# A change to a kernel

A Trainium2 kernel in raw Bass. Each change is traced through the code before it is run; then its result is given, and at the end why.

## The inputs

From the reference program:

~~~python
kernel_name = 'mk_gnn_ffn_d2_gnn_r8_d41df2'
~~~

The reference program's inputs, by name, type and shape:

~~~text
x: float32 [6250, 256]
src: int32 [100000]
dst: int32 [100000]
edge_weight: float32 [100000]
L0_gnn_W0: float32 [256, 256]
L0_gnn_as0: float32 [4, 64]
L0_gnn_ad0: float32 [4, 64]
L0_gnn_b0: float32 [256]
L0_gnn_W1: float32 [256, 256]
L0_gnn_as1: float32 [4, 64]
L0_gnn_ad1: float32 [4, 64]
L0_gnn_b1: float32 [256]
L0_gnn_W2: float32 [256, 256]
L0_gnn_as2: float32 [4, 64]
L0_gnn_ad2: float32 [4, 64]
L0_gnn_b2: float32 [256]
L0_ffn_Wr: float32 [256, 8]
L0_ffn_W1s: float32 [256, 1024]
L0_ffn_b1s: float32 [1024]
L0_ffn_W2s: float32 [1024, 256]
L0_ffn_b2s: float32 [256]
L0_ffn_W1p: float32 [8, 256, 1024]
L0_ffn_b1p: float32 [8, 1024]
L0_ffn_W2p: float32 [8, 1024, 256]
L0_ffn_b2p: float32 [8, 256]
L1_gnn_W1: float32 [256, 256]
L1_gnn_b1: float32 [256]
L1_gnn_W2: float32 [256, 256]
L1_gnn_b2: float32 [256]
L1_ffn_sW1: float32 [256, 256]
L1_ffn_sb1: float32 [256]
L1_ffn_sW2: float32 [256, 128]
L1_ffn_sb2: float32 [128]
L1_ffn_sW3: float32 [128, 256]
L1_ffn_sb3: float32 [256]
L1_ffn_eW1: float32 [4, 256, 128]
L1_ffn_eb1: float32 [4, 128]
L1_ffn_eW2: float32 [4, 128, 64]
L1_ffn_eb2: float32 [4, 64]
L1_ffn_eW3: float32 [4, 64, 256]
L1_ffn_eb3: float32 [4, 256]
L1_ffn_gW: float32 [256, 4]
L1_ffn_gb: float32 [4]
~~~

## The kernel

This version passes the check below. Parts that the changes do not touch are left out, as marked.

~~~python
from contextlib import ExitStack
import numpy as np
import concourse.bass as bass
from concourse import mybir
F32 = mybir.dt.float32
I32 = mybir.dt.int32
U32 = mybir.dt.uint32
BF16 = mybir.dt.bfloat16
ALU = mybir.AluOpType
ACT = mybir.ActivationFunctionType
AX = mybir.AxisListType
P = 128
D = 256
NN = 6250
NE = 100000
NT = -(-NN // P)
NP = NT * P
EC = -(-NE // P)
EP = EC * P
H = 4
# ... lines 21 to 30 left out
GB = W * GP
NG = -(-EC // GB)
# ... lines 33 to 38 left out
SLOTS = 2 * GB
# ... lines 40 to 44 left out
AW = D + 2 * H
HB = H * GB
TB = NG * GB
UT = 7
NB = NT // UT
CH = UT * P // 2
assert UT * NB == NT and CH <= 512
E0, F0 = 8, 1024
E1 = 4
FILL = 13
GS = 2 * P
SHG = -(-NP // GS)
MAXG = SHG + 2 * NP // GS + E0
# ... lines 58 to 63 left out
class Stage(ExitStack):
    def __init__(self, kit):
        super().__init__()
        self.kit, self.sems = kit, []
    def sb(self, name, shape, dt=F32):
        self.kit.n += 1
        return self.enter_context(self.kit.nc.sbuf_tensor(f"{name}_{self.kit.n}", shape, dt))
    def ps(self, name, shape, dt=F32):
        self.kit.n += 1
        n = int(np.prod(shape[1:]))
        whole = self.enter_context(self.kit.nc.psum_tensor(f"{name}_{self.kit.n}", [P, -(-n // 512) * 512], dt))
# ... lines 75 to 79 left out
    def sem(self, name):
        self.kit.n += 1
        if not self.sems:
            self.callback(self.zero_sems)
        s = self.kit.nc.alloc_semaphore(f"{name}_{self.kit.n}")
        self.sems.append(s)
        return s
    def pool_sem(self, name):
        self.kit.n += 1
        return self.kit.nc.alloc_semaphore(f"{name}_{self.kit.n}")
# ... lines 90 to 93 left out
            def _(pool):
                for s in self.sems:
                    pool.sem_clear(s)
        for s in self.sems:
            nc.release_semaphore(s)
class Chain:
    def __init__(self, eng, sem):
        self.eng, self.sem, self.n = eng, sem, 0
    def link(self, ins):
        self.n += 1
        ins.then_inc(self.sem, 1)
        self.eng.wait_ge(self.sem, self.n)
def ds(start, size=1):
    return bass.ds(start, size)
def constants(nc, kit, c):
    with kit.stage() as st:
        zeroed = st.sem("zeroed")
        made = st.sem("made")
        counted = st.sem("counted")
# ... lines 113 to 115 left out
            def _(pool):
                nc.gpsimd.memset(c.ident[:, :], 0.0).then_inc(zeroed, 1)
                nc.gpsimd.memset(c.ones[:, :], 1.0).then_inc(made, 1)
                pool.wait_ge(zeroed, 1)
                nc.gpsimd.affine_select(out=c.ident[:, :], in_=c.ident[:, :], compare_op=ALU.not_equal,
                                        fill=1.0, base=0, pattern=[[-1, P]], channel_multiplier=1
                                        ).then_inc(made, 1)
                nc.gpsimd.iota(iota_i[:, :], pattern=[[1, P + 1]], base=0, channel_multiplier=0
                               ).then_inc(counted, 1)
            @block.vector
            def _(dve):
                dve.wait_ge(counted, 1)
                nc.vector.tensor_copy(c.iota[:, :], iota_i[:, :]).then_inc(made, 1)
def step_tables(nc, kit, c, a):
    with kit.stage() as st:
        sb, ps, sem = st.sb, st.ps, st.sem
# ... lines 132 to 161 left out
        zsp = sb("zsp", [P, EC * 8])
# ... lines 163 to 171 left out
        loaded = sem("loaded")
        dve_own = sem("dve_own")
        numbered = sem("numbered")
        table = sem("table")
        filled = sem("filled")
        counted = sem("counted")
        summed = sem("summed")
        chosen = sem("chosen")
        fetched = st.pool_sem("fetched")
# ... lines 181 to 188 left out
        answered = st.pool_sem("answered")
        with nc.Block() as block:
            @block.sync
            def _(sp):
                sp.dma_start(dst_i[:, :], a["dst"][1:1 + EP].rearrange("(p j) -> p j", p=P)).then_inc(loaded, 16)
                sp.dma_start(prev_i[:, :], a["dst"][0:EP].rearrange("(p j) -> p j", p=P)).then_inc(loaded, 16)
                sp.dma_start(next_i[:, :], a["dst"][2:2 + EP].rearrange("(p j) -> p j", p=P)).then_inc(loaded, 16)
                e = a["dst"][1:1 + EP].rearrange("(t q) -> t q", q=P)
                sp.dma_start(c.t_dst[0:EC, :], e).then_inc(table, 16)
                sp.dma_start(last_i[:, :], e[:, P - 1:P].rearrange("t o -> o t"), allow_slow_non_contiguous=True
                             ).then_inc(ends_in, 16)
                sp.wait_ge(numbered, 2)
                sp.dma_start(c.t_dst[EC:TROWS, :], c.far_i[0:TROWS - EC, :]).then_inc(table, 16)
                sp.wait_ge(cleared, 2)
                full, tail = ROWC * P * P, ROWR * P
                for rows, of in ((rows_i, a["src"]), (rows_w, a["edge_weight"])):
                    sp.dma_start(rows[:, 0:ROWC, :], of[0:full].rearrange("(k p q) -> p k q", p=P, q=P)
                                 ).then_inc(lined, 16)
                    sp.dma_start(rows[0:ROWR, ROWC, :], of[full:full + tail].rearrange("(p q) -> p q", q=P)
                                 ).then_inc(lined, 16)
                sp.wait_ge(numbered, 3)
                sp.dma_start(c.spread.rearrange("(p j) c -> p (j c)", p=P), zsp[:, 0:EC * H]).then_inc(filled, 16)
                width = FILL * D
# ... lines 212 to 221 stand in the diff
                nc.gpsimd.iota(c.far_i[:, :], pattern=[[0, P]], base=FAR, channel_multiplier=0).then_inc(numbered, 1)
                nc.gpsimd.memset(zsp[:, :], 0.0).then_inc(numbered, 1)
                pool.wait_ge(asked, 1)
                pool.wait_ge(table, 2 * 16)
                pool.indirect_dma_start(found_i[:, :], None, c.t_dst,
                                        bass.IndirectOffsetOnAxis(ap=sought_i[:, 0:1], axis=0)).then_inc(answered, 16)
                pool.wait_ge(chosen, 1)
                for k in range(GC):
                    at = bass.IndirectOffsetOnAxis(ap=te_i[:, k:k + 1], axis=0)
                    pool.indirect_dma_start(rows_d[:, k, :], None, c.t_dst, at).then_inc(fetched, 16)
            @block.vector
            def _(dve):
# ... lines 234 to 239 left out
                dve.wait_ge(numbered, 2)
# ... lines 241 to 248 left out
                dve.wait_ge(loaded, 48)
# ... lines 250 to 339 left out
            def _(act):
                act.wait_ge(ends_put, 1)
                for j in range(2):
                    nc.scalar.activation(c.last[:, j * (EC // 2):(j + 1) * (EC // 2)], plast[:, j, 0:EC // 2], ACT.Copy
                                         ).then_inc(ends_kept, 1)
# ... lines 345 to 369 left out
    return pool.indirect_dma_start(c.spread, bass.IndirectOffsetOnAxis(ap=c.first_edge[:, t:t + 1], axis=0),
                                   c.logit[:, t, H:2 * H], None, bounds_check=EP - 1, oob_is_err=False)
def norm_stage(nc, kit, c, a, X, add, outs, want, route=None):
    project, turn = want == "project", want != "rows"
    with kit.stage() as st:
        sb, ps, sem = st.sb, st.ps, st.sem
        xin = sb("xin", [P, 2 * UT, D]) if add == "input" else None
        xs = sb("xs", [P, UT, D]) if turn else None
        stats = sb("stats", [P, UT, 6])
        mv = sb("mv", [P, UT, 2])
        rstd, std = sb("rstd", [P, UT, 1]), sb("std", [P, UT, 1])
        eps = sb("eps", [P, 1])
        varied = sem("varied")
        rooted = sem("rooted")
        pT = [ps(f"pT{k}", [P, 2, P]) for k in range(2)] if turn else None
        loaded = st.pool_sem("loaded")
        read = sem("read")
        own = sem("own")
        summed = sem("summed")
        normed = sem("normed")
# ... lines 390 to 392 left out
        stored = sem("stored")
        passed = [sem(f"passed{k}") for k in range(4)]
# ... lines 395 to 404 left out
        with nc.Block() as block:
            if project:
                @block.gpsimd
                def _(pool):
                    def scatter(i):
                        for k in range(UT):
                            pool.wait_ge(hkept, i * UT + (k + 1 + UT))
                            first_terms(pool, c, i * UT + k).then_inc(spread, 16)
# ... lines 413 to 425 left out
                def _(pool):
                    with pool.Fori(0, NB) as i:
                        pool.wait_ge(read, i + 1)
                        pool.sem_inc(passed[3], 1)
                        pool.dma_start(xin[:, ds((i & 1) * UT, UT), :], a["x"][ds(i * (UT * P), UT * P), :].rearrange(
                            "(k p) d -> p k d", p=P)).then_inc(loaded, 16)
                        pool.wait_ge(loaded, (i + 1) * 16)
                        pool.sem_inc(passed[3], 1)
            if want in ("rows", "both"):
                @block.sync
                def _(sp):
                    with sp.Fori(0, NB) as i:
                        if want == "rows":
                            sp.wait_ge(normed, (i + 1) * UT)
                        else:
                            sp.wait_ge(rowed, i + 2)
                        sp.dma_start(outs["rows"][ds(i * (UT * P), UT * P), :].rearrange("(k p) d -> p k d", p=P),
                                     outs["rows_sb"][:, ds(i * UT, UT), :]).then_inc(stored, 16)
                    sp.wait_ge(stored, 16 * NB)
            elif project:
                @block.sync
                def _(sp):
                    for k in range(UT):
                        sp.sem_inc(hstored[k], 16)
                    with sp.Fori(0, NB) as i:
                        for k in range(UT):
                            sp.wait_ge(hkept, i * UT + (k + 1 + UT))
                            r = ds((i * UT + k) * P, P)
                            sp.dma_start(outs["rows"][r, :], hs[:, k, 0:RW]).then_inc(hstored[k], 16)
                    for k in range(UT):
                        sp.wait_ge(hstored[k], 16 * NB + 16)
            @block.vector
            def _(dve):
# ... lines 459 to 461 left out
                with dve.Fori(0, NB) as i:
                    o = i * 3
                    tiles = ds(i * UT, UT)
# ... lines 465 to 593 left out
def block_tables(nc, kit, c, a):
    L = len(c.wps)
    with kit.stage() as st:
        sb, ps, sem = st.sb, st.ps, st.sem
        far = sb("far", [2, TB * P - EP])
        none = sb("none", [H, TB * P - EP])
        cut = sb("cut", [1, 2, NG, 1])
# ... lines 601 to 603 left out
        filled, stored, cuts, loaded = sem("filled"), sem("stored"), sem("cuts"), sem("loaded")
# ... lines 605 to 608 left out
        pa = ps("pa", [P, L, 2, 2 * H])
        w_loaded = [sem(f"w_loaded{l}") for l in range(L)]
        clear, w_turned, w_kept, prod, done = sem("clear"), sem("w_turned"), sem("w_kept"), sem("prod"), sem("done")
# ... lines 612 to 620 left out
        own, asked, placed, shifted = sem("own"), sem("asked"), sem("placed"), sem("shifted")
# ... lines 622 to 659 left out
            def _(pool):
                for i in range(NB):
                    pool.wait_ge(asked, i + 1)
                    for t in range(i * UT, (i + 1) * UT):
                        pool.indirect_dma_start(found_i[:, t, :], None, c.t_dst,
                                                bass.IndirectOffsetOnAxis(ap=block_i[:, t:t + 1], axis=0)
                                                ).then_inc(answered[i], 16)
# ... lines 667 to 741 left out
def attention_pass(nc, kit, c, table, accs):
    OWN = -(-EC * H // AW)
    with kit.stage() as st:
        sb, ps, sem = st.sb, st.ps, st.sem
        rows = sb("rows", [P, SLOTS, AW])
        hot = [sb(f"hot{j}", [P, 2, P]) for j in range(2)]
        ix = sb("ix", [P, 2, GB], I32)
        zero = sb("zero", [1, AW], BF16)
        terms = sb("terms", [P, H, GB])
        x, up, top = sb("x", [HB, P]), sb("up", [HB, P]), sb("top", [HB, P])
# ... lines 752 to 755 left out
        run = sb("run", [1, 2, 2, HB])
# ... lines 757 to 772 left out
        link = sem("link")
        re_read, filled, wrote, got = sem("re_read"), sem("filled"), sem("wrote"), sem("got")
        at_end, rows_in, rows_out, brought = sem("at_end"), sem("rows_in"), sem("rows_out"), sem("brought")
# ... lines 776 to 779 left out
        own = free[:, 0:EC * H].rearrange("p (j h) -> p j h", h=H)
# ... lines 781 to 786 left out
        passed = [sem(f"passed{k}") for k in range(4)]
        LINKS = 13
# ... lines 789 to 796 left out
            def _(sp):
                sp.dma_start(own, c.spread.rearrange("(p j) c -> p j c", p=P)).then_inc(re_read, 16)
                sp.wait_ge(filled, 1)
                sp.dma_start(c.d_rows[:, 0:EP].rearrange("h (p j) -> p h j", p=P), node).then_inc(wrote, 16)
                sp.wait_ge(wrote, 16)
                for h in range(H):
                    sp.dma_start(c.dT[h * GB:(h + 1) * GB, :, :],
                                 c.d_rows[h, :].rearrange("(m b q) -> b m q", b=GB, q=P)).then_inc(got, 16)
                with sp.Fori(0, NG // 2) as i:
                    for h in range(2):
                        m = i * 2 + h
                        sp.wait_ge(carried, m + 1)
                        sp.dma_start(run[0:1, h, :, :], c.pass_d[ds(m), :, :]).then_inc(run_in[h], 16)
# ... lines 810 to 1051 left out
def edge_pass(nc, kit, c, table, accs):
    with kit.stage() as st:
        sb, ps, sem = st.sb, st.ps, st.sem
        rows = sb("rows", [P, SLOTS, D])
        hot = [sb(f"hot{j}", [P, 2, P]) for j in range(2)]
        ix = sb("ix", [P, 2, GB], I32)
        zero = sb("zero", [1, D], BF16)
# ... lines 1059 to 1063 left out
        saved, added = sem("saved"), sem("added")
# ... lines 1065 to 1072 left out
        passed = [sem(f"passed{k}") for k in range(4)]
# ... lines 1074 to 1077 left out
        with nc.Block() as block:
# ... lines 1079 to 1154 left out
            def _(act):
                with act.Fori(0, NG) as m:
                    low, high = tiles_of(act, m)
                    act.wait_ge(saved, m + 1)
                    with act.Fori(low, high) as n:
                        u = m + n
                        act.wait_ge(summed, u + 1)
                        nc.scalar.activation(accs[:, ds(n), 0:D].rearrange("p o d -> p (o d)"),
                                             acc[:, ds(u & 1), 0:D].rearrange("p o d -> p (o d)"), ACT.Copy
                                             ).then_inc(kept, 1)
            @block.tensor
            def _(pe):
# ... lines 1167 to 1170 left out
                with pe.Fori(0, NG // 2) as i:
                    for h in range(2):
                        m = i * 2 + h
                        tiles = tiles_of(pe, m)
# ... lines 1175 to 1196 left out
def attention_end(nc, kit, c, table, accs, outs):
    project = "sbuf" not in outs
    with kit.stage() as st:
        sb, ps, sem = st.sb, st.ps, st.sem
# ... lines 1201 to 1209 left out
        loaded = [sem(f"loaded{i}") for i in range(NB)]
        stored = [sem(f"stored{k}") for k in range(UT)]
        own, fin_made, turned = sem("own"), sem("fin_made"), sem("turned")
# ... lines 1213 to 1215 left out
        passed = [sem(f"passed{k}") for k in range(4)]
        def ring2(k):
            return UT + max(k - 1, 0)
        with nc.Block() as block:
            if project:
                @block.gpsimd
                def _(pool):
                    for t in range(NT):
                        pool.wait_ge(hkept, t + 1 + UT)
                        first_terms(pool, c, t).then_inc(spread, 16)
                    pool.wait_ge(spread, 16 * NT)
            @block.vector
            def _(dve):
# ... lines 1229 to 1249 left out
                for i in range(NB):
                    o = i * 3 + links
                    tiles = slice(i * UT, (i + 1) * UT)
# ... lines 1253 to 1263 left out
                    for k in range(UT):
                        t = slice(i * UT + k, i * UT + k + 1)
                        bias = c.gbias[:, :].rearrange("p (o d) -> p o d", o=1)
# ... lines 1267 to 1273 left out
                def _(sp):
                    for i in range(NB):
                        sp.dma_start(own_row[:, i * UT:(i + 1) * UT, :], table[i * (UT * P):(i + 1) * (UT * P), 0:D]
                                     .rearrange("(k p) d -> p k d", p=P)).then_inc(loaded[i], 16)
                    for i in range(NB):
                        sp.wait_ge(loaded[i], 16)
                @block.scalar
                def _(act):
                    act.wait_ge(differed, 1)
                    nc.scalar.activation(part[:, :, :, :], gone[:, :, :, :], ACT.Exp).then_inc(exped, 1)
# ... lines 1284 to 1342 left out
def mix_end(nc, kit, c, acc, table, outs):
    with kit.stage() as st:
        sb, ps, sem = st.sb, st.ps, st.sem
# ... lines 1346 to 1352 left out
        prod, hkept, made, squared = sem("prod"), sem("hkept"), sem("made"), sem("squared")
# ... lines 1354 to 1356 left out
            def _(sp):
                for i in range(NB):
                    sp.dma_start(outs["sbuf"][:, i * UT:(i + 1) * UT, :],
                                 table[i * UT * P:(i + 1) * UT * P, :].rearrange("(k p) d -> p k d", p=P)
                                 ).then_inc(emb_in, 16)
                    sp.wait_ge(emb_in, (i + 1) * 16)
# ... lines 1363 to 1424 left out
def router(nc, kit, c, pG, E, gbias, at_f, w1, w2, gate):
    with kit.stage() as st:
        sb, ps, sem = st.sb, st.ps, st.sem
# ... lines 1428 to 1434 left out
        own, asked, given = sem("own"), sem("asked"), sem("given")
        with nc.Block() as block:
            @block.vector
            def _(dve):
# ... lines 1439 to 1475 left out
                iota = c.iota[:, 0:E].rearrange("p (o e) -> p o e", o=1).to_broadcast([P, NT, E])
# ... lines 1477 to 1483 left out
            def _(act):
                act.wait_ge(asked, 1)
                nc.scalar.activation(ex[:, :, :], ex[:, :, :], ACT.Exp).then_inc(given, 1)
                act.wait_ge(asked, 2)
                nc.scalar.activation(dd[:, :, :], dd[:, :, :], ACT.Exp).then_inc(given, 1)
                if gbias is not None:
                    act.wait_ge(asked, 3)
                    nc.scalar.activation(w2[:, :, :], w2[:, :, :], ACT.Exp).then_inc(given, 1)
def assign_slots(nc, kit, c, pick, slot_i, group_i):
    with kit.stage() as st:
        sb, ps, sem = st.sb, st.ps, st.sem
        row_i, row = sb("row_i", [P, 1], I32), sb("row", [P, 1])
        before = sb("before", [P, P])
# ... lines 1497 to 1502 left out
        zero = sb("zero", [P, E0])
        first = sb("first", [P, E0 + 2])
        base = sb("base", [P, 1, E0])
# ... lines 1506 to 1508 left out
        numbered, own, ready, summed = sem("numbered"), sem("own"), sem("ready"), sem("summed")
        with nc.Block() as block:
            @block.gpsimd
            def _(pool):
                nc.gpsimd.iota(row_i[:, :], pattern=[[0, 1]], base=0, channel_multiplier=1).then_inc(numbered, 1)
            @block.tensor
            def _(pe):
                pe.wait_ge(ready, 1)
                nc.tensor.matmul(pre[:, :], before[:, :], tot[:, :], start=True, stop=True)
                nc.tensor.matmul(cnt[:, :], c.ones[:, :], tot[:, :], start=True, stop=True).then_inc(summed, 1)
            @block.vector
            def _(dve):
                v = nc.vector
                ch = Chain(dve, own)
                iota = c.iota[:, 0:E0].rearrange("p (o e) -> p o e", o=1).to_broadcast([P, NT, E0])
# ... lines 1524 to 1535 left out
                dve.wait_ge(numbered, 1)
                ch.link(v.tensor_copy(row[:, :], row_i[:, :]))
                v.tensor_scalar(before[:, :], c.iota[:, 0:P], row[:, :], None, ALU.is_gt).then_inc(ready, 1)
# ... lines 1539 to 1544 left out
                ch.link(v.tensor_tensor_scan(first[:, 2:], ng[:, :], zero[:, :], float(SHG), ALU.add, ALU.add))
                ch.link(v.tensor_copy(group_i[:, :], first[0:1, :]))
                ch.link(v.tensor_scalar(base[:, 0, :], first[:, 1:E0 + 1], float(GS), -1.0, ALU.mult, ALU.add))
                ch.link(v.tensor_tensor(base[:, 0, :], base[:, 0, :], pre[:, :], ALU.add))
                ch.link(v.tensor_tensor(rank[:, :, :], rank[:, :, :], base[:, :, :].to_broadcast([P, NT, E0]), ALU.add))
                for j in range(2):
# ... lines 1551 to 1557 stand in the diff
        w2 = [sb(f"w2{b}", [P, FT0, D]) for b in range(2)]
        b1 = [sb(f"b1{b}", [P, FT0]) for b in range(2)]
        b2 = [sb(f"b2{b}", [P, D]) for b in range(2)]
# ... lines 1561 to 1566 stand in the diff
        put = st.pool_sem("put")
        got = sem("got")
        xt_put = sem("xt_put")
        up = sem("up")
# ... lines 1571 to 1577 stand in the diff
        def experts(eng, body):
            body((0, SHG), 0, 1)
            with eng.Fori(0, E0 // 2) as i:
                body([eng.value_load(group_i[0:1, ds(i * 2 + (1 + j))], min_val=SHG, max_val=MAXG)
                      for j in range(2)], 1, i + 1)
                body([eng.value_load(group_i[0:1, ds(i * 2 + (2 + j))], min_val=SHG, max_val=MAXG)
                      for j in range(2)], 0, i + 2)
        def load_weights(pool, e, b):
            for to, fr in ((w1[b][:, :, :], a["W1all"][e, :, :].rearrange("o (k p) f -> p (o k) f", p=P)),
                           (w2[b][:, :, :], a["W2all"][e, :, :].rearrange("o (f p) d -> p (o f) d", p=P)),
                           (b1[b][:, :], a["b1all"][e, :, :].rearrange("o p f -> p (o f)")),
                           (b2[b][:, :], a["b2all"][e, :].to_broadcast([P, D]))):
                pool.dma_start(to, fr).then_inc(w_loaded[b], 16)
# ... lines 1591 to 1609 stand in the diff
                    if not isinstance(g, int) or g:
                        sp.wait_ge(xt_put, g)
                        sp.sem_inc(passed[4], 1)
                    for a in range(P // 32):
                        to = xg[a * 32:a * 32 + 32, :, :].rearrange("i k (u j) -> i (k u) j", j=32)
                        for k in range(2):
                            at = k * P + a * 32
# ... lines 1617 to 1642 stand in the diff
                pe.sem_inc(down, 2)
                def expert(span, b, loads):
                    pe.wait_ge(w_loaded[b], loads * 64)
                    pe.sem_inc(passed[1], 1)
                    with pe.Fori(*span) as g:
# ... lines 1648 to 1655 left out
                        pe.wait_ge(made, g + 1)
                        pe.sem_inc(passed[1], 1)
                        for t in range(2):
# ... lines 1659 to 1664 left out
                            ins.then_inc(down, 1)
                experts(pe, expert)
            @block.scalar
            def _(act):
                act.sem_inc(bent, FT0)
                def expert(span, b, loads):
                    act.wait_ge(w_loaded[b], loads * 64)
                    act.sem_inc(passed[2], 1)
                    with act.Fori(*span) as g:
                        act.wait_ge(down, g * 2 + 2)
                        for f in range(FT0):
                            act.wait_ge(up, g * FT0 + (f + 1))
                            act.sem_inc(passed[2], 1)
                            nc.scalar.activation(hT[:, f, :], p1[f % 4][:, :], ACT.Gelu, bias=b1[b][:, f:f + 1]
                                                 ).then_inc(bent, 1)
                experts(act, expert)
            @block.vector
# ... lines 1682 to 1687 stand in the diff
                        dve.wait_ge(up, g * FT0)
# ... lines 1689 to 1743 stand in the diff
                act.wait_ge(stored, 16 * NB)
            @block.vector
            def _(dve):
# ... lines 1747 to 1777 stand in the diff
        sw1, sw2, sw3 = sb("sw1", [P, 2, D]), sb("sw2", [P, 2, P]), sb("sw3", [P, D])
        ew1, ew2, ew3 = sb("ew1", [P, E1, 2, P]), sb("ew2", [P, E1, P]), sb("ew3", [P, 2, D])
        sb1, sb2, sb3 = sb("sb1", [P, 2]), sb("sb2", [P, 1]), sb("sb3", [P, D])
        eb1, eb2, eb3 = sb("eb1", [P, E1]), sb("eb2", [P, 2]), sb("eb3", [P, E1, D])
        h1 = sb("h1", [P, 6, UT * P])
# ... lines 1783 to 1788 left out
        loaded, up, bent, down, added, stored = (sem(x) for x in (
            "loaded", "up", "bent", "down", "added", "stored"))
        emptied, turned, flat, gates_out, gated, biased = (sem(x) for x in (
            "emptied", "turned", "flat", "gates_out", "gated", "biased"))
        spread = [sem(f"spread{b}") for b in range(2)]
        passed = [sem(f"passed{k}") for k in range(3)]
        UPS = 2 * (6 + 3)
        NL = 15
        with nc.Block() as block:
            @block.sync
            def _(sp):
                sp.wait_ge(emptied, 1)
                for to, fr in (
# ... lines 1802 to 1816 left out
                    sp.dma_start(to, fr).then_inc(loaded, 16)
                for o in range(2):
                    sp.dma_start(eb2[o * 64:o * 64 + 64, :], a["L1_ffn_eb2"][:, o:E1:2], allow_slow_non_contiguous=True
                                 ).then_inc(loaded, 16)
                sp.wait_ge(flat, 2)
                for k in range(2):
                    sp.dma_start(c.gates[k * P:k * P + gate_t[k].shape[0], :], gate_t[k][:, :]).then_inc(gates_out, 16)
                sp.wait_ge(gates_out, 32)
                per_head = c.gates.rearrange("(t k o) q -> o k t q", k=2, o=2)
                def gates(i):
# ... lines 1827 to 1833 left out
                for i in range(NB):
# ... lines 1835 to 1837 left out
                    sp.wait_ge(added, (i + 1) * UT + 1)
                    sp.dma_start(out[i * UT * P:(i + 1) * UT * P, :].rearrange("(k p) d -> p k d", p=P),
                                 X[:, i * UT:(i + 1) * UT, :]).then_inc(stored, 16)
# ... lines 1841 to 1887 left out
            def _(act):
# ... lines 1889 to 1894 left out
                with act.Fori(0, NB) as i:
                    act.wait_ge(down, i * UT + 1)
                    for m in range(2):
                        cols = slice(m * CH, (m + 1) * CH)
                        for j in range(9):
# ... lines 1900 to 1902 left out
                            if j < 6:
                                to, fr = h1[:, j, cols], pb[:, 0:CH]
                                bias = sb1[:, j:j + 1] if j < 2 else eb1[:, j - 2:j - 1]
                            elif j == 6:
                                to, fr, bias = h2[:, cols], pb[:, 0:CH], sb2[:, :]
                            else:
                                to, fr, bias = g2[:, j - 7, cols], pb[:, 0:CH], eb2[:, j - 7:j - 6]
                            nc.scalar.activation(to, fr, ACT.Relu, bias=bias).then_inc(bent, 1)
            @block.vector
            def _(dve):
                v = nc.vector
                v.memset(ew2[:, :, :], 0.0).then_inc(emptied, 1)
                dve.sem_inc(added, 1)
                dve.wait_ge(loaded, NL * 16)
                dve.wait_ge(flat, 2)
                for i in range(NB):
# ... lines 1919 to 1935 left out
                    for t in range(UT):
                        n = i * UT + t
                        dve.wait_ge(down, n + 2)
                        dve.wait_ge(biased, n * 5 + 5)
                        v.tensor_tensor(X[:, n, :], X[:, n, :], p3[t % 4][:, 0:D], ALU.add).then_inc(added, 1)
class Consts:
    pass
def loads(nc, kit, pairs):
    with kit.stage() as st:
        loaded = st.sem("loaded")
        with nc.Block() as block:
            @block.sync
            def _(sp):
                for to, fr in pairs:
                    sp.dma_start(to, fr).then_inc(loaded, 16)
                sp.wait_ge(loaded, 16 * len(pairs))
def program(nc, a, out):
    kit = Kit(nc)
    c = Consts()
    def dram(name, shape, dt=F32):
        return nc.dram_tensor(name, shape, dt).ap()
    c.t_dst = dram("t_dst", [TROWS, P], I32)
    c.spread = dram("spread", [EP, H])
    c.pens = dram("pens", [2, TB * P])
# ... lines 1960 to 1967 stand in the diff
        c.ident, c.ones = whole.sb("ident", [P, P]), whole.sb("ones", [P, P])
        c.iota = whole.sb("iota", [P, P + 1])
        c.idx = whole.sb("idx", [P, IDXC], I32)
        c.ew = whole.sb("ew", [P, NG * GB])
        c.drel = whole.sb("drel", [P, GMAX])
        c.units = whole.sb("units", [1, 4, P], I32)
        c.steps = whole.sb("steps", [1, 2 * P], I32)
        accs = whole.sb("accs", [P, NT, AW])
        X = accs[:, :, 0:D]
# ... lines 1977 to 1986 left out
            c.last = gat.sb("last", [P, EC])
# ... lines 1988 to 2003 left out
        with kit.stage() as rest:
            xT = rest.sb("xT", [P, 2, NP])
            gate = rest.sb("gate", [P, NT, E1])
            gw, gb = rest.sb("gw", [P, 2, E1]), rest.sb("gb", [P, 1, E1])
            with kit.stage() as st:
                with kit.stage() as moe:
                    rows = moe.sb("rows", [P, NT, D])
                    pick = moe.sb("pick", [P, NT, 2])
                    w1, w2 = moe.sb("w1", [P, NT, 1]), moe.sb("w2", [P, NT, 1])
                    slot_i = moe.sb("slot_i", [P, NT, 2], I32)
                    group_i = moe.sb("group_i", [1, E0 + 2], I32)
                    wr = moe.sb("wr", [P, 2, E0])
                    loads(nc, kit, [(wr[:, :, :], a["L0_ffn_Wr"].rearrange("(k p) e -> p k e", p=P))])
                    with kit.stage() as route:
                        pG = route.ps("pG", [P, NT, E0])
                        norm_stage(nc, kit, c, a, X, "input", {"sbuf": xT, "rows": slots_in, "rows_sb": rows}, "both",
                                   (wr, pG))
# ... lines 2021 to 2028 stand in the diff
                b = st.sb("b", [P, D])
                loads(nc, kit, [
                    (w[:, 0:2, :], a["W1T"].rearrange("(k p) n -> p k n", p=P)),
                    (w[:, 2:4, :], a["W2T"].rearrange("(k p) n -> p k n", p=P)),
                    (c.gbias[:, :], a["L1_gnn_b1"].rearrange("(o n) -> o n", o=1).to_broadcast([P, D])),
                    (b[:, :], a["L1_gnn_b2"].rearrange("(o n) -> o n", o=1).to_broadcast([P, D])),
# ... lines 2035 to 2039 left out
                rows = st.sb("rows", [P, NT, D])
# ... lines 2041 to 2047 left out
                           route.sb("w2", [P, NT, 1]), gate)
            experts_relu(nc, kit, c, a, xT, gate, X, out)
def add_into(nc, kit, to, ap):
    with kit.stage() as st:
        done = st.sem("done")
        with nc.Block() as block:
            @block.vector
            def _(dve):
                nc.vector.tensor_tensor(to, to, ap, ALU.add).then_inc(done, 1)
def inverse_norms(nc, kit, s):
    with kit.stage() as st:
        rooted, own = st.sem("rooted"), st.sem("own")
        with nc.Block() as block:
            @block.scalar
            def _(act):
                nc.scalar.activation(s[:, :], s[:, :], ACT.Sqrt).then_inc(rooted, 1)
            @block.vector
            def _(dve):
                dve.wait_ge(rooted, 1)
                nc.vector.tensor_scalar(s[:, :], s[:, :], 1e-12, None, ALU.max).then_inc(own, 1)
                dve.wait_ge(own, 1)
                nc.vector.reciprocal(s[:, :], s[:, :]).then_inc(own, 1)
# ... lines 2070 to 2098 left out
~~~

## The check

Each version is built for the chip and then run in the instruction-level simulator with its race detector on. The run must end, and the outputs must be finite and agree with the reference within bounds. A version can fail by a data race, a semaphore race, a deadlock, NaN or inf, wrong values, a read of memory that it has not written, or a refusal by the build. The simulator fills memory that was never written with NaN and refuses most reads of bytes that still belong to an earlier tile.

## Change 1, to the kernel above

~~~diff
--- before.py
+++ after.py
@@ -212,10 +212,7 @@
                 empty = c.slots_in[NP:(MAXG + 1) * GS, :].rearrange("(f p r) d -> f p (r d)", p=P, r=FILL)
                 for f in range(empty.shape[0]):
                     sp.dma_start(empty[f, :, :], zsp[:, 0:width]).then_inc(filled, 16)
-                few = (SHG + 2 * NP // GS) * GS
-                sp.dma_start(c.slots_out[few:, :].rearrange("(p r) d -> p (r d)", p=P),
-                             zsp[:, 0:((MAXG + 1) * GS - few) // P * D]).then_inc(filled, 16)
-                sp.wait_ge(filled, (empty.shape[0] + 2) * 16)
+                sp.wait_ge(filled, (empty.shape[0] + 1) * 16)
             @block.gpsimd
             def _(pool):
                 nc.gpsimd.iota(gnum_i[:, :], pattern=[[P, GC]], base=0, channel_multiplier=1).then_inc(numbered, 1)
@@ -1551,7 +1548,7 @@
                     ch.link(v.tensor_tensor(hit[j][:, :, :], hit[j][:, :, :], rank[:, :, :], ALU.mult))
                     ch.link(v.tensor_reduce(slot[:, :, j], hit[j][:, :, :], AX.X, ALU.add))
                 ch.link(v.tensor_copy(slot_i[:, :, :], slot[:, :, :]))
-def experts_gelu(nc, kit, c, a, rows, slot_i, group_i, slots_in, slots_out, hT):
+def experts_gelu(nc, kit, c, a, rows, slot_i, gates, group_i, slots_in, X, hT, room):
     with kit.stage() as st:
         sb, ps, sem = st.sb, st.ps, st.sem
         w1 = [sb(f"w1{b}", [P, 2, F0]) for b in range(2)]
@@ -1561,6 +1558,13 @@
         xg = sb("xg", [P, 2, GS])
         xt = sb("xt", [P, 2, GS])
         ys = sb("ys", [P, 2, D])
+        SLOTS = (MAXG + 1) * 2
+        kind = room[:, 0:SLOTS * 2].rearrange("p (s c) -> p s c", c=2)
+        kind_of = room[:, 512:512 + NT * 4].rearrange("p (t j c) -> p t j c", j=2, c=2)
+        zero = room[:, 1024:1024 + D]
+        spare_i = sb("spare_i", [P, SLOTS], I32)
+        node_i = sb("node_i", [P, NT], I32)
+        to_row = sb("to_row", [P, 2], I32)
         p1 = [ps(f"p1{k}", [P, GS]) for k in range(4)]
         p2 = [ps(f"p2{k}", [P, D]) for k in range(2)]
         w_loaded = [st.pool_sem(f"w_loaded{b}") for b in range(2)]
@@ -1571,7 +1575,10 @@
         bent = sem("bent")
         down = sem("down")
         made = sem("made")
-        stored = sem("stored")
+        mixed, ranked = sem("mixed"), sem("ranked")
+        numbered, own, listed, filled = sem("numbered"), sem("own"), sem("listed"), sem("filled")
+        kind_got, emptied = sem("kind_got"), sem("emptied")
+        kind_put, stored = st.pool_sem("kind_put"), st.pool_sem("stored")
         done = sem("done")
         passed = [sem(f"passed{k}") for k in range(5)]
         LOADS = P // 32 * 2 * 16
@@ -1591,19 +1598,47 @@
         with nc.Block() as block:
             @block.gpsimd
             def _(pool):
+                nc.gpsimd.iota(node_i[:, :], pattern=[[P, NT]], base=0, channel_multiplier=1).then_inc(numbered, 1)
+                nc.gpsimd.iota(spare_i[:, :], pattern=[[1, SLOTS]], base=0, channel_multiplier=SLOTS
+                               ).then_inc(numbered, 1)
                 load_weights(pool, slice(0, 1), 0)
                 load_weights(pool, slice(1, 2), 1)
                 for t in range(NT):
                     for j in range(2):
                         pool.indirect_dma_start(slots_in, bass.IndirectOffsetOnAxis(ap=slot_i[:, t, j:j + 1], axis=0),
                                                 rows[:, t, :], None).then_inc(put, 16)
+                pool.wait_ge(emptied, 1)
+                for t in range(2 * SHG):
+                    pool.dma_start(c.routed[t * P:(t + 1) * P, :], zero).then_inc(stored, 16)
+                pool.wait_ge(listed, 1)
+                pool.wait_ge(filled, 16)
+                for t in range(NT):
+                    for j in range(2):
+                        pool.indirect_dma_start(c.slot_of, bass.IndirectOffsetOnAxis(ap=slot_i[:, t, j:j + 1], axis=0),
+                                                kind_of[:, t, j, :], None).then_inc(kind_put, 16)
+                pool.wait_ge(done, 1)
+                load_weights(pool, slice(2, 3), 0)
+                pool.wait_ge(stored, SHG * 32)
+                def scatter(i, o):
+                    span = [pool.value_load(group_i[0:1, ds(i * 2 + (o + j))], min_val=SHG, max_val=MAXG)
+                            for j in range(2)]
+                    with pool.Fori(*span) as g:
+                        pool.wait_ge(made, g + 2)
+                        pool.sem_inc(passed[0], 1)
+                        for t in range(2):
+                            pool.wait_ge(stored, g * 32 + t * 16)
+                            pool.sem_inc(passed[0], 1)
+                            pool.indirect_dma_start(c.routed,
+                                                    bass.IndirectOffsetOnAxis(ap=to_row[:, t:t + 1], axis=0),
+                                                    ys[:, t, :], None, compute_op=ALU.add).then_inc(stored, 16)
                 with pool.Fori(0, E0 // 2 - 1) as i:
                     for b in range(2):
-                        pool.wait_ge(done, i * 2 + (b + 1))
+                        scatter(i, 1 + b)
+                        pool.wait_ge(done, i * 2 + (b + 2))
                         pool.sem_inc(passed[0], 1)
-                        load_weights(pool, ds(i * 2 + (2 + b)), b)
-                pool.wait_ge(done, E0 - 1)
-                load_weights(pool, slice(E0, E0 + 1), 0)
+                        load_weights(pool, ds(i * 2 + (3 + b)), 1 - b)
+                for b in range(2):
+                    scatter(E0 // 2 - 1, 1 + b)
             @block.sync
             def _(sp):
                 def load(g):
@@ -1617,26 +1652,28 @@
                             sp.dma_start(to[:, k * GS // 32:(k + 1) * GS // 32, :],
                                          slots_in[ds(g * GS, GS), at:at + 32].rearrange("(u i) j -> i u j", i=32)
                                          ).then_inc(got, 16)
-                def store(g):
-                    sp.wait_ge(made, g + 2)
-                    sp.dma_start(slots_out[ds(g * GS, GS), :].rearrange("(k p) d -> p k d", p=P), ys[:, :, :]
-                                 ).then_inc(stored, 16)
-                sp.sem_inc(stored, 16)
+                def load_kind(g):
+                    sp.dma_start(kind[:, ds(g * 2, 2), :],
+                                 c.slot_of[ds(g * GS, GS), :].rearrange("(k p) c -> p k c", p=P)).then_inc(kind_got, 16)
                 load(0)
                 load(1)
+                sp.wait_ge(listed, 1)
+                sp.dma_start(c.slot_of.rearrange("(p s) c -> p s c", p=P), kind[:, :, :]).then_inc(filled, 16)
                 with sp.Fori(0, SHG - 2) as g:
                     load(g + 2)
-                    store(g)
                 sp.wait_ge(put, 2 * NT * 16)
                 load(SHG)
-                store(SHG - 2)
+                sp.wait_ge(filled, 16)
+                sp.sem_inc(kind_got, SHG * 16)
+                sp.wait_ge(kind_put, 2 * NT * 16)
+                load_kind(SHG)
                 last = sp.value_load(group_i[0:1, E0 + 1:E0 + 2], min_val=SHG + E0, max_val=MAXG)
-                with sp.Fori(SHG - 1, last - 1) as g:
-                    load(g + 2)
-                    store(g)
-                store(last - 1)
-                sp.wait_ge(stored, last * 16 + 16)
+                with sp.Fori(SHG + 1, last + 1) as g:
+                    load(g)
+                    load_kind(g)
+                sp.wait_ge(stored, last * 32)
                 sp.wait_ge(got, last * LOADS + LOADS)
+                sp.wait_ge(kind_got, last * 16 + 16)
                 sp.sem_inc(passed[4], 1)
             @block.tensor
             def _(pe):
@@ -1682,6 +1719,15 @@
             def _(dve):
                 v = nc.vector
                 dve.sem_inc(made, 1)
+                ch = Chain(dve, own)
+                v.memset(zero, 0.0).then_inc(emptied, 1)
+                dve.wait_ge(numbered, 2)
+                ch.link(v.tensor_scalar(spare_i[:, :], spare_i[:, :], P - 1, None, ALU.bitwise_and))
+                v.memset(kind[:, :, 1], 0.0)
+                for j in range(2):
+                    v.tensor_copy(kind_of[:, :, j, 0], node_i[:, :])
+                    v.tensor_copy(kind_of[:, :, j, 1], gates[j][:, :, 0])
+                v.tensor_scalar(kind[:, :, 0], spare_i[:, :], float(NP), None, ALU.add).then_inc(listed, 1)
                 def copy(g):
                     dve.wait_ge(got, g * LOADS + LOADS)
                     if not isinstance(g, int) or g:
@@ -1689,55 +1735,74 @@
                     dve.sem_inc(passed[3], 1)
                     v.transpose(xt[:, :, :].rearrange("p k s -> p (k s)"), xg[:, :, :].rearrange("p k s -> p (k s)")
                                 ).then_inc(xt_put, 1)
+                def rows_out(g, b):
+                    for t in range(2):
+                        dve.wait_ge(down, g * 2 + (3 + t))
+                        dve.sem_inc(passed[3], 1)
+                        ins = v.tensor_tensor(ys[:, t, :], p2[t][:, :], b2[b][:, :], ALU.add)
+                    ins.then_inc(mixed, 1)
+                    dve.wait_ge(mixed, g + 1)
+                def shared():
+                    dve.wait_ge(w_loaded[0], 64)
+                    with dve.Fori(0, SHG - 1) as g:
+                        copy(g + 1)
+                        dve.wait_ge(made, g + 1)
+                        rows_out(g, 0)
+                        x = X[:, ds(g * 2, 2), :]
+                        v.tensor_tensor(x, x, ys[:, :, :], ALU.add).then_inc(made, 1)
+                    g, n = SHG - 1, NT - (SHG - 1) * 2
+                    copy(g + 1)
+                    dve.wait_ge(made, g + 1)
+                    rows_out(g, 0)
+                    x = X[:, g * 2:NT, :]
+                    v.tensor_tensor(x, x, ys[:, 0:n, :], ALU.add).then_inc(made, 1)
+                    dve.wait_ge(made, SHG + 1)
+                    dve.sem_inc(done, 1)
                 def expert(span, b, loads):
+                    if isinstance(loads, int):
+                        return shared()
                     dve.wait_ge(w_loaded[b], loads * 64)
                     dve.sem_inc(passed[3], 1)
                     with dve.Fori(*span) as g:
                         copy(g + 1)
-                        dve.wait_ge(stored, (g + 1) * 16)
-                        for t in range(2):
-                            dve.wait_ge(down, g * 2 + (3 + t))
-                            dve.sem_inc(passed[3], 1)
-                            ins = v.tensor_tensor(ys[:, t, :], p2[t][:, :], b2[b][:, :], ALU.add)
-                        ins.then_inc(made, 1)
+                        dve.wait_ge(stored, g * 32)
+                        dve.wait_ge(made, g + 1)
+                        dve.wait_ge(kind_got, g * 16 + 16)
+                        dve.sem_inc(passed[3], 1)
+                        v.tensor_copy(to_row[:, :], kind[:, ds(g * 2, 2), 0]).then_inc(ranked, 1)
+                        rows_out(g, b)
+                        v.tensor_tensor(ys[:, :, :], ys[:, :, :], kind[:, ds(g * 2, 2), 1:2].to_broadcast([P, 2, D]),
+                                        ALU.mult).then_inc(made, 1)
                     dve.wait_ge(made, span[1] + 1)
                     dve.sem_inc(done, 1)
                 copy(0)
                 experts(dve, expert)
-def combine(nc, kit, c, slot_i, w1, w2, slots_out, X, emb, table):
-    R = 4
+def combine(nc, kit, c, X, emb, table):
+    R = 3
     with kit.stage() as st:
         sb, sem = st.sb, st.sem
-        shared = sb("shared", [P, R, D])
-        routed = sb("routed", [P, R, 2, D])
+        routed = sb("routed", [P, R, UT, D])
         stats = sb("stats", [P, UT, 6])
-        mv = sb("mv", [P, UT, 2])
-        std, rstd, eps = sb("std", [P, UT]), sb("rstd", [P, UT]), sb("eps", [P, 1])
+        mv = sb("mv", [P, 2, UT, 2])
+        std, rstd, eps = sb("std", [P, 2, UT]), sb("rstd", [P, UT]), sb("eps", [P, 1])
         loaded = [sem(f"loaded{k}") for k in range(R)]
-        got = [st.pool_sem(f"got{k}") for k in range(R)]
         own, added, varied, rooted = sem("own"), sem("added"), sem("varied"), sem("rooted")
         normed, stored = sem("normed"), sem("stored")
         with nc.Block() as block:
             @block.sync
             def _(sp):
-                for t in range(NT):
-                    if t >= R:
-                        sp.wait_ge(added, t - R + 1)
-                    sp.dma_start(shared[:, t % R, :], slots_out[t * P:(t + 1) * P, :]).then_inc(loaded[t % R], 16)
-            @block.gpsimd
-            def _(pool):
-                for t in range(NT):
-                    if t >= R:
-                        pool.wait_ge(added, t - R + 1)
-                    for j in range(2):
-                        pool.indirect_dma_start(routed[:, t % R, j, :], None, slots_out,
-                                                bass.IndirectOffsetOnAxis(ap=slot_i[:, t, j:j + 1], axis=0)
-                                                ).then_inc(got[t % R], 16)
+                for i in range(NB):
+                    if i >= R:
+                        sp.wait_ge(added, i - R + 1)
+                    sp.dma_start(routed[:, i % R, :, :],
+                                 c.routed[i * UT * P:(i + 1) * UT * P, :].rearrange("(k p) d -> p k d", p=P)
+                                 ).then_inc(loaded[i % R], 16)
             @block.scalar
             def _(act):
                 for i in range(NB):
                     act.wait_ge(varied, i + 2)
-                    nc.scalar.activation(std[:, :], mv[:, :, 1], ACT.Sqrt, bias=eps[:, :]).then_inc(rooted, 1)
+                    nc.scalar.activation(std[:, i % 2, :], mv[:, i % 2, :, 1], ACT.Sqrt, bias=eps[:, :]
+                                         ).then_inc(rooted, 1)
                     act.wait_ge(normed, (i + 1) * UT)
                     act.dma_start(table[i * UT * P:(i + 1) * UT * P, :].rearrange("(k p) d -> p k d", p=P),
                                   emb[:, i * UT:(i + 1) * UT, :]).then_inc(stored, 16)
@@ -1747,31 +1812,31 @@
                 v = nc.vector
                 ch = Chain(dve, own)
                 v.memset(eps[:, :], LN_EPS).then_inc(varied, 1)
-                def add(t):
-                    dve.wait_ge(loaded[t % R], (t // R + 1) * 16)
-                    ch.link(v.tensor_tensor(X[:, t, :], X[:, t, :], shared[:, t % R, :], ALU.add))
-                    dve.wait_ge(got[t % R], (t // R + 1) * 32)
-                    ch.link(v.scalar_tensor_tensor(out=X[:, t, :], in0=routed[:, t % R, 0, :], scalar=w1[:, t, :],
-                                                   in1=X[:, t, :], op0=ALU.mult, op1=ALU.add))
-                    v.scalar_tensor_tensor(out=X[:, t, :], in0=routed[:, t % R, 1, :], scalar=w2[:, t, :],
-                                           in1=X[:, t, :], op0=ALU.mult, op1=ALU.add).then_inc(added, 1)
-                for i in range(NB):
-                    tiles = range(i * UT, (i + 1) * UT)
-                    for t in tiles:
-                        add(t)
-                    dve.wait_ge(added, tiles.stop)
-                    for k, t in enumerate(tiles):
-                        ins = v.bn_stats(stats[:, k, :], X[:, t, :])
+                def vary(i):
+                    tiles = X[:, i * UT:(i + 1) * UT, :]
+                    dve.wait_ge(loaded[i % R], (i // R + 1) * 16)
+                    v.tensor_tensor(tiles, tiles, routed[:, i % R, :, :], ALU.add).then_inc(added, 1)
+                    dve.wait_ge(added, i + 1)
+                    for k in range(UT):
+                        ins = v.bn_stats(stats[:, k, :], X[:, i * UT + k, :])
                     ch.link(ins)
                     for k in range(UT):
-                        ins = v.bn_aggr(mv[:, k, :], stats[:, k, :])
+                        ins = v.bn_aggr(mv[:, i % 2, k, :], stats[:, k, :])
                     ins.then_inc(varied, 1)
+                    dve.wait_ge(varied, i + 2)
+                def norm(i):
                     dve.wait_ge(rooted, i + 1)
-                    ch.link(v.reciprocal(rstd[:, :], std[:, :]))
-                    for k, t in enumerate(tiles):
-                        v.tensor_scalar(emb[:, t, :], X[:, t, :], mv[:, k, 0:1], rstd[:, k:k + 1],
+                    ch.link(v.reciprocal(rstd[:, :], std[:, i % 2, :]))
+                    for k in range(UT):
+                        t = i * UT + k
+                        v.tensor_scalar(emb[:, t, :], X[:, t, :], mv[:, i % 2, k, 0:1], rstd[:, k:k + 1],
                                         ALU.subtract, ALU.mult).then_inc(normed, 1)
-                    dve.wait_ge(normed, tiles.stop)
+                    dve.wait_ge(normed, (i + 1) * UT)
+                for i in range(NB + 1):
+                    if i < NB:
+                        vary(i)
+                    if i:
+                        norm(i - 1)
 def experts_relu(nc, kit, c, a, xT, gate, X, out):
     with kit.stage() as st:
         sb, ps, sem = st.sb, st.ps, st.sem
@@ -1960,8 +2025,10 @@
     c.d_rows = dram("d_rows", [H, TB * P])
     c.pass_d = dram("pass_d", [NG, 2, HB])
     c.gates = dram("gates", [NT * E1, P])
-    slots_in, slots_out = (dram(n, [(MAXG + 1) * GS, D]) for n in ("slots_in", "slots_out"))
-    c.slots_in, c.slots_out = slots_in, slots_out
+    slots_in = dram("slots_in", [(MAXG + 1) * GS, D])
+    c.slots_in = slots_in
+    c.slot_of = dram("slot_of", [(MAXG + 1) * GS, 2])
+    c.routed = dram("routed", [NP + P, D])
     table = [dram(f"table{k}", [NP, RW]) for k in range(2)]
     emb = dram("emb", [NP, D])
     with kit.stage() as whole:
@@ -2021,8 +2088,8 @@
                         router(nc, kit, c, pG, E0, None, pick, w1, w2, None)
                     assign_slots(nc, kit, c, pick, slot_i, group_i)
                     hT = xT[:, 0, 0:FT0 * GS].rearrange("p (f s) -> p f s", f=FT0)
-                    experts_gelu(nc, kit, c, a, rows, slot_i, group_i, slots_in, slots_out, hT)
-                    combine(nc, kit, c, slot_i, w1, w2, slots_out, X, rows, emb)
+                    experts_gelu(nc, kit, c, a, rows, slot_i, (w1, w2), group_i, slots_in, X, hT, xT[:, 1, :])
+                    combine(nc, kit, c, X, rows, emb)
                 sumsq = st.sb("sumsq", [P, NT])
                 w = st.sb("w", [P, 4, D])
                 c.gbias = st.sb("gbias", [P, D])
~~~

### Trace

1. Hunks in order.
- step_tables: the `slots_out` zeroing is removed and the `filled` wait drops by 16.
- experts_gelu signature and buffers: `kind`, `kind_of` and `zero` inside `room` (= `xT[:, 1, :]`), plus `spare_i`, `node_i`, `to_row`.
- Semaphores: `mixed, ranked, numbered, own, listed, filled, kind_got, emptied, kind_put, stored`.
- Pool: iotas, zeroing of `c.routed`, scatter of `kind_of` into `c.slot_of`, `scatter` with accumulate, reordered weight loads.
- SP: stores removed; `load_kind` and a changed loop.
- DVE: table set-up, `rows_out`, `shared`, new expert body.
- combine: three slots of `routed`, doubled `mv` and `std`.
- program: `slots_out` replaced by `slot_of` and `routed`; the calls follow.

2. Sizes. NT = 49, NP = 6272, SHG = 25, MAXG = 25 + 49 + 8 = 82. `slot_of` has 83*256 = 21248 = 128*166 rows, so `(p s)` with SLOTS = 166 is exact. In `room`, `kind` takes 0..331, `kind_of` 512..707 and `zero` 1024..1279; row 1 of `xT` has 6272 columns, and `hT` uses only row 0. No overlap.

3. The `filled` count in step_tables: `empty` is 14976 rows = 128*13*9, so nine DMAs, plus the `spread` one, make ten. `(9 + 1) * 16` matches.

4. Is `routed` written before accumulation, spare rows included? It has 6400 rows; `for t in range(2 * SHG)` writes 50 tiles of 128, all of it. `pool.wait_ge(stored, SHG * 32)` is 800 = 50*16, the total of those DMAs. Closed.

5. Repeated destinations in one accumulating scatter? The Trainium skill's DMA page says a repeated index in one DMA loses addends. A spare slot n holds (n & 127) + 6272, and within one 128-slot tile those differ by partition. Real entries are node numbers below 6272, and one expert's group should hold a node at most once if the two picks differ, a point in left-out routing lines. Between scatters, `pool.wait_ge(stored, g * 32 + t * 16)` leaves none in flight. For g=25: 800, then 816; for g=26: 832. These hold.

6. `made` by hand: `sem_inc` gives 1, the 25 shared groups raise it to 26. Group 25 waits 26 and leaves 27, which is pool's `g + 2`. Before overwriting `ys` and `to_row` in group 26, DVE waits `stored` 832, meaning both scatters of group 25 have landed. Good.

7. Weights: index 0 is shared, in buffer 0. After `done` 1, index 2 goes to buffer 0. In the loop, i=0 b=0 scatters expert 1, waits `done` 2, loads index 3 into buffer 1; b=1 scatters expert 2, waits 3, loads 4 into buffer 0. At i=2 the last load is index 8. The final two scatters cover experts 7 and 8. Each wait has its increment, and no cycle shows.

8. Start-up: could SP's `wait_ge(listed, 1)` deadlock after `load(1)`? `load(1)` needs `xt_put` 1 from `copy(0)`, which DVE reaches after `listed`. DVE needs only pool's two iotas first. It runs on. Pool's `kind_put` scatters follow `filled` 16, and `load_kind(SHG)` follows all 98 of them, so `slot_of` is ordered.

9. Can increments of a later `load_kind` meet DVE's `dve.wait_ge(kind_got, g * 16 + 16)`? SP adds 400, issues `load_kind(25)`, then loops `load(g)`, `load_kind(g)` from g=26. SP never waits on `kind_got` until the end. The only throttle is `sp.wait_ge(xt_put, g)` in `load(g)`.

10. First trip: SP issues `load(25)` and `load_kind(25)`. `load(26)` waits `xt_put` 26, given by `copy(25)` in the last shared group, which waits for `got` and not for `kind_got`. SP then issues `load(26)` and `load_kind(26)`. DVE in group 25 does `copy(26)`, raising `xt_put` to 27, so SP may also go through `load(27)` and issue `load_kind(27)`. Only afterwards does DVE wait for `kind_got` >= 416. Three DMAs can then be in flight on one counter.

11. Does the queue order their completion? The DMA page says completion is not FIFO per issuing engine, and warns that with two DMAs in flight on one semaphore the threshold can be met by the later one's early engines while the earlier has not landed. Here 400 + 10 from group 25 and 6 from group 26 makes 416. The `got` waits do not help: they cover the `load` DMAs, not `load_kind`.

12. Middle trip g=40: DVE waits 656 after `copy(41)`, with `load_kind(41)` and perhaps `load_kind(42)` outstanding. The overlap persists. By contrast `got` is safe: `load(g)` cannot issue until `copy(g-1)` has seen the whole of `load(g-1)`. The old `stored` was serialised through `made`, and `kind_got` has no such link. The result is an ambiguous wait, and with it a read of `kind[:, ds(g * 2, 2), 0]` that may precede its write.

13. Remaining: `shared` last group has n = 49 - 48 = 1, so X[:, 48:49] matches `ys[:, 0:1]`. `mixed` g+1 closes the RAW on `ys`. In combine, `loaded[i % R]` is per slot, refilled after `added`; ACT writes `std[i%2]` after `varied` i+2, and DVE reads it after `rooted` i+1. No wrong link. Operands: the int32 `bitwise_and` is immediate and in SBUF; the simulated dtype rule is not stated for it, and the Trainium skill describes raw-bit mode with immediates as valid.

14. Weighing: arithmetic, coverage and counts hold. The fault is the single `kind_got` counter for overlapping `load_kind` DMAs, met at expert group 25, the first routed one. The unordered read of `kind` is its consequence, so the semaphore race ranks first, a data race second. The forecast is a semaphore race.

Verdict before the run: it fails with a semaphore race (chance of passing: 17 in 100).

### Result

The version passed the check. It also gave the right result on a Trainium2 chip.

## Why change 1 passed

A near version failed with a data race:

~~~text
RaceCondition: Single-core race (core 0)
READ(routed) without proper synchronization with prior op WRITE(routed) that updates stored_620 to 1616, but this READ only waited on stored_620 >= 1600 since its last clear or decrement (48 increments before that are not counted). Both are SDMA packets (numbered per (queue, engine) ring, over the whole run, in the order their producers registered them): prior is packet #2891 on SWDGE queue 0 (qPoolDynamic) engine 3; current is packet #2892 on SWDGE queue 0 (qPoolDynamic) engine 3: same ring (engine 3), but no packet from #2891 up to (not including) #2892 carries DMB, and a bit on the later pa [cut]
[cut]
~~~

From that version to this one:

~~~diff
--- before.py
+++ after.py
@@ -1627,4 +1627,6 @@
                         pool.sem_inc(passed[0], 1)
                         for t in range(2):
+                            pool.wait_ge(stored, g * 32 + t * 16)
+                            pool.sem_inc(passed[0], 1)
                             pool.indirect_dma_start(c.routed,
                                                     bass.IndirectOffsetOnAxis(ap=to_row[:, t:t + 1], axis=0),
~~~

The place most open to doubt is `dve.wait_ge(kind_got, g * 16 + 16)` with two or more `load_kind` DMAs in flight. It likely holds because SP issues `load_kind(g)` before `load(g + 1)`, and DVE runs `copy(g + 1)`, which waits for all of `got` for that load, before the `kind_got` wait. Both DMAs have slowest dimensions of 128 or 32, so each uses 16 engines. The DMA page says a semaphore increment lands only after every earlier write from that engine. Full `got` for `load(26)` therefore implies `load_kind(25)` has landed, data and increments, so `kind_got` already holds 416 when DVE waits.

The deciding rule for the near version is stated by both the message and the DMA page: two DMAs through one engine are not ordered, and an accumulate needs the earlier one's semaphore. The message names a READ of `routed` that waited only for 1600 while the prior WRITE brings `stored` to 1616. That is g = 50, t = 1. The line that differs, `pool.wait_ge(stored, g * 32 + t * 16)`, asks for 1600 + 16 = 1616. Without it, both tiles' scatters can overlap; likely they meet on spare rows, since `spare_i & 127` gives each tile the same range 6272 to 6399.

The trace in hindsight. Step 11 went wrong: "The `got` waits do not help: they cover the `load` DMAs, not `load_kind`." It assumed that a semaphore says nothing about other DMAs on the same rings. The skill page's "not FIFO per issuing engine" warning concerns a later DMA on fewer engines; here both use 16, and each increment is a strongly ordered write that follows all earlier writes of its engine. The order in `load(g)` then `load_kind(g)`, with `copy(g + 1)` ahead of the `kind_got` wait, showed it before the run. The 10 + 6 mix cannot be what DVE meets at that wait, since `load(26)`'s full `got` came first.

Step 10's "Three DMAs can then be in flight on one counter" is false for the same reason: `load_kind(27)` follows `load(27)`, which waits for `copy(26)`, and by then `load_kind(25)` has landed, so at most two are in flight. Steps 12 and 14 inherit the error. Step 5 quoted the right wait for the accumulating scatters but did not say why it is needed: the two tiles share spare rows. Its remaining counts, 800, 816 and 832, recount correctly.

To carry over. When several DMAs share one semaphore, check whether another full wait covers a later DMA on the same rings and engines before calling the count ambiguous. For accumulating scatters, check that each waits for the one before it.
